# A change to a kernel

A Trainium2 kernel in raw Bass. Each change is traced through the code before it is run; then its result is given, and at the end why.

## The inputs

The reference program's inputs, by name, type and shape:

~~~text
x: float32 [4, 512, 512]
ctx_2048: float32 [4, 1601, 512]
g_xattn: float32 [1]
g_ffn: float32 [1]
L0_ffn_w_gate: float32 [512, 2048]
L0_ffn_w_up: float32 [512, 2048]
L0_ffn_w_down: float32 [2048, 512]
~~~

## The kernel

This version passes the check below. Parts that the changes do not touch are left out, as marked.

~~~python
from contextlib import ExitStack
import concourse.bass as bass
from concourse import mybir
F32 = mybir.dt.float32
F32R = mybir.dt.float32r
BF16 = mybir.dt.bfloat16
F16 = mybir.dt.float16
U32 = mybir.dt.uint32
ALU = mybir.AluOpType
ACT = mybir.ActivationFunctionType
AX = mybir.AxisListType
P = 128
HEADS = 16
HD = 32
EPS = 1e-5
MASKED = -1e30
S_BANKS = 2
M_BANKS = 3
P_RING = 8
def gated_cross_attention_ffn(nc, x, ctx_kv, g_xattn, g_ffn, w_gate, w_up, w_down, out):
    B, SQ, D = x.shape
    SK = ctx_kv.shape[1]
    INNER = w_gate.shape[1]
    QT = SQ // P
    HG = P // HD
    G = D // P
    UNITS = B * G
    KT = -(-SK // P)
    KLAST = SK - (KT - 1) * P
    SHIFT = SK - SQ
    SKP = SK + SK % 2
    SCALE = float(HD) ** -0.5
    VW = HD + 1
# ... lines 34 to 37 left out
    MASKW = P + 2
# ... lines 39 to 52 left out
    CHUNKS = [(t, a, w) for t in range(QT) for a, w in max_chunks(t)]
    NCH = len(CHUNKS)
    PER_T = [len(max_chunks(t)) for t in range(QT)]
    EXPS = 2 * KT
    GROUPS = -(-KT // 4)
    TG = GROUPS + 1
# ... lines 59 to 63 left out
    with ExitStack() as outer:
        def sem(name):
            return outer.enter_context(nc.semaphore(name))
        def keep(name, shape, dt=F32):
            return outer.enter_context(nc.sbuf_tensor(name, shape, dt))
        x_sb = keep("x_sb", [P, UNITS, QT, P])
# ... lines 70 to 122 stand in the diff
            if kind < 2:
                w = (w_gate, w_up)[kind].rearrange("(c p) n -> p c n", p=P)
                src = w[:, 2 * half:2 * half + 2, SQ * j:SQ * j + SQ]
            else:
                src = w_down[SQ * j:SQ * j + SQ, :].rearrange("(p m) d -> p m d", m=M)[:, 2 * half:2 * half + 2, :]
            sp.dma_start(dst, src).then_inc(w_loaded[q % 3], 16)
        with ExitStack() as ctx:
            def sb(name, shape, dt=F32):
                return ctx.enter_context(nc.sbuf_tensor(name, shape, dt))
            def pb(name, shape, dt=F32):
                return ctx.enter_context(nc.psum_tensor(name, shape, dt))
            kv_sb = sb("kv_sb", [P, 2, KT, P])
            v_ones = sb("v_ones", [P, 2, KT, HG, VW + 1])
            kT_hi = sb("kT_hi", [P, SKP], F32R)
            kT_lo = sb("kT_lo", [P, SKP], F32R)
            qT_hi = sb("qT_hi", [P, SQ], F32R)
            qT_lo = sb("qT_lo", [P, SQ], F32R)
            k_stack = sb("k_stack", [3 * HD + 1, 4 * 2, SKP], F32R)
            q_stack = sb("q_stack", [3 * HD + 1, 4 * 2, SQ], F32R)
            xq = sb("xq", [P, 2, QT, P])
            probs = sb("probs", [P, P_RING, SQ])
            oT = sb("oT", [64 + VW, 2, SQ])
            ident_b = sb("ident_b", [P, P], BF16)
            mask_k = sb("mask_k", [P, MASKW], BF16)
            mask_q = sb("mask_q", [P, P], BF16)
            mean_u = sb("mean_u", [P, UNITS, QT])
            rstd_u = sb("rstd_u", [P, UNITS, QT])
            max_part = sb("max_part", [P, 2, 2, NCH])
# ... lines 151 to 157 stand in the diff
            ps_max = [pb(f"ps_max{i}", [P, 512]) for i in range(M_BANKS)]
            ps_s = [pb(f"ps_s{i}", [P, 512]) for i in range(S_BANKS)]
            ps_o = pb("ps_o", [P, 512])
            ps_t = pb("ps_t", [P, 512])
            ps_m = pb("ps_m", [P, 512])
            consts_zero = sem("consts_zero")
# ... lines 164 to 167 left out
            unit_stats = sem("unit_stats")
            xq_ready = sem("xq_ready")
            t_ready = sem("t_ready")
            hi_ready = sem("hi_ready")
            lo_ready = sem("lo_ready")
            stack_loaded = [sem(f"stack_loaded{i}") for i in range(4)]
            scan_loaded = sem("scan_loaded")
            scan_read = sem("scan_read")
            amax_ready = sem("amax_ready")
# ... lines 177 to 179 left out
            max_read = sem("max_read")
# ... lines 181 to 183 left out
            s_ready = sem("s_ready")
            exp_done = sem("exp_done")
            pv_done = sem("pv_done")
# ... lines 187 to 192 left out
            def all_periods(eng, period):
                period(0, 0, True, 2)
                with eng.Fori(0, LOOPS) as it:
                    for c in range(1, 4):
                        period(it, c, True, 2)
# ... lines 198 to 207 stand in the diff
                return n * p + last + 1 + M_BANKS
# ... lines 209 to 214 left out
            def _(sp):
# ... lines 216 to 218 left out
                def load_kv(b, g, par):
# ... lines 220 to 223 left out
                    sp.dma_start(kv_sb[0:KLAST, par, KT - 1, :], src[(KT - 1) * P:SK, :]
                                 ).then_inc(kv_loaded[par], 16)
                def load_x(b):
                    for g in range(G):
# ... lines 228 to 234 stand in the diff
                        sp.dma_start(w_raw[:, i, :], src[n]).then_inc(scan_loaded, 16)
                def fill_stacks(v, par, r):
# ... lines 237 to 261 left out
                def period(it, c, more, left):
                    par, r = c // 2, c % 2
# ... lines 264 to 270 stand in the diff
                        if c == 1:
                            load_kv((it + 1) // 2, 2 * ((it + 1) % 2) + 1, 1)
                        else:
# ... lines 274 to 280 stand in the diff
            @block.gpsimd
# ... lines 282 to 293 stand in the diff
                                       base=0, pattern=[[-1, P]], channel_multiplier=1)
                pool.affine_select(out=mask_k[:, :], in_=mask_k[:, :], compare_op=ALU.is_gt, fill=MASKED,
# ... lines 296 to 301 stand in the diff
                        pool.wait_ge(pv_done, 2 * EXPS * (v - 1) + P_RING)
                    pool.sem_inc(pool_passed, 1)
                    pool.tensor_copy(v_ones[:, par, 0:KT - 1, :, 0:HD],
                                     kv_sb[:, par, 0:KT - 1, :].rearrange("p t (h d) -> p t h d", h=HG)
                                     ).then_inc(v_ready, 1)
# ... lines 307 to 312 stand in the diff
                    if c == 0 or (c == 2 and more):
                        copy_v(2 * it + par + 1, it + 1 + par, 1 - par)
# ... lines 315 to 318 left out
            @block.scalar
# ... lines 320 to 335 stand in the diff
                                   ACT.Copy).then_inc(row_copied, 1)
                def copy_o(p, c):
                    act.wait_ge(pv_done, EXPS * (p + 1) + P_RING)
                    act.wait_ge(ot_ready, p + 1)
# ... lines 340 to 364 stand in the diff
                                copy_o(p - 1, (c + 3) % 4)
# ... lines 366 to 376 left out
            def _(dve):
# ... lines 378 to 406 stand in the diff
                    dve.wait_ge(max_scored, 2 * NCH * p + i + 1)
                    dve.tensor_reduce(max_part[:, c % 2, hh, n:n + 1], ps_max[i % M_BANKS][:, 0:CHUNKS[n][2]],
                                      AX.X, ALU.max).then_inc(max_read, 1)
# ... lines 410 to 418 left out
                def add_attention(p, c, u):
# ... lines 420 to 423 left out
                    for hh in range(2):
                        last = dve.scalar_tensor_tensor(
                            att[:, :, hh, :], o[:, :, 64 * hh:64 * hh + HD], tanhs[:, 0:1],
                            den_inv[:, :, hh:hh + 1].to_broadcast([P, QT, HD]), ALU.mult, ALU.mult)
                    last.then_inc(tail_chain, 1)
                    dve.wait_ge(tail_chain, 2 * p + 2)
# ... lines 430 to 455 stand in the diff
                    dve.wait_ge(scale_chain, 1)
# ... lines 457 to 462 left out
                    dve.reciprocal(w_scale[:, :], inv_scale[:, :]).then_inc(scale_chain, 1)
# ... lines 464 to 476 stand in the diff
                        for chunk in chunks_at(p, c, kt, left):
                            read_max(*chunk)
                        if kt == 2:
                            prev = 2 * it - 1 if c == 0 else 2 * it + (c - 1) // 2
                            if not (isinstance(p, int) and p == 0):
# ... lines 482 to 489 stand in the diff
            def _(pe):
                pe.sem_inc(pv_done, P_RING)
                pe.sem_inc(ot_ready, 2)
# ... lines 493 to 509 stand in the diff
                    t, a, w = CHUNKS[n]
                    bank = ps_max[i % M_BANKS]
                    pe.wait_ge(max_read, max_reads_before(p, i))
# ... lines 513 to 519 left out
                def max_row(p, c, hh):
                    pe.wait_ge(neg_ready, 2 * (p + 1))
                    for t in range(QT):
# ... lines 523 to 537 stand in the diff
                    K, q0, e = key_rows(kt), q_start(kt), 2 * kt + hh
                    pe.wait_ge(exp_done, EXPS * p + e + 1 + S_BANKS)
# ... lines 540 to 546 left out
                def turn_o(p, c):
# ... lines 548 to 551 left out
                    last.then_inc(ot_ready, 1)
                for i in range(TG):
                    turn(0, 1, 0, i)
# ... lines 555 to 565 stand in the diff
                    first = isinstance(p, int) and p == 0
                    if left == 2:
                        if first:
                            pe.wait_ge(stack_loaded[1], 16 * STACK_DMAS)
                        else:
                            pe.wait_ge(stack_loaded[(c + 2) % 4], 16 * STACK_DMAS * (it + 1 + c // 2))
                    for kt in range(KT):
                        chunks = chunks_at(p, c, kt, left)
# ... lines 574 to 585 stand in the diff
                            turn_o(p - 1, (c + 3) % 4)
# ... lines 587 to 608 left out
        with ExitStack() as ctx:
            def sb(name, shape, dt=F32):
                return ctx.enter_context(nc.sbuf_tensor(name, shape, dt))
# ... lines 612 to 618 left out
            xn = sb("xn", [P, QT, G, P])
            xT_hi = sb("xT_hi", [P, G, SQ], F16)
            xT_lo = sb("xT_lo", [P, G, SQ], F16)
# ... lines 622 to 636 left out
            factors = sem("factors")
            xn_ready = sem("xn_ready")
            xt_turned = sem("xt_turned")
            xt_hi_ready = sem("xt_hi_ready")
            xt_lo_ready = sem("xt_lo_ready")
# ... lines 642 to 644 left out
            silu_ready = sem("silu_ready")
            hid_ready = sem("hid_ready")
# ... lines 647 to 654 left out
            y_ready = sem("y_ready")
# ... lines 656 to 662 stand in the diff
                return kind, *(w[:, j, 2 * half:2 * half + 2, :] for w in (wd_hi, wd_lo))
            def raw(q):
# ... lines 665 to 675 stand in the diff
                    load_piece(sp, q)
# ... lines 677 to 686 left out
            def _(act):
                def split(q):
# ... lines 689 to 703 stand in the diff
                        s = i % 2
                        act.wait_ge(gate_ready, n + 1)
                        if not (first and i < 2):
# ... lines 707 to 715 stand in the diff
                        act.activation(mag[:, i % M, :], hid[:, s, :], ACT.Abs).then_inc(mag_ready, 1)
                        act.activation(hid_hi[:, i % M, :], hid[:, s, :], ACT.Copy).then_inc(hid_hi_ready, 1)
# ... lines 718 to 739 stand in the diff
                    dve.scalar_tensor_tensor(lo, raw(q), w_scale[:, kind:kind + 1], hi, ALU.mult, ALU.subtract
                                             ).then_inc(w_rest, 1)
                def select(k):
                    dve.wait_ge(mag_ready, M * (k + 1))
                    dve.tensor_tensor(beats[:, 0:3, :], mag[:, 0:3, :], mag[:, 1:4, :], ALU.is_ge)
                    dve.tensor_tensor(beats[:, 3:5, :], mag[:, 0:2, :], mag[:, 2:4, :], ALU.is_ge)
                    dve.tensor_tensor(beats[:, 5, :], mag[:, 0, :], mag[:, 3, :], ALU.is_ge
                                      ).then_inc(beats_ready, 1)
                    dve.wait_ge(beats_ready, k + 1)
                    dve.tensor_tensor(wins[:, 0:2, :], beats[:, 0:2, :], beats[:, 3:5, :], ALU.add)
                    dve.tensor_tensor(wins[:, 2, :], beats[:, 2, :], beats[:, 3, :], ALU.subtract)
                    dve.tensor_tensor(wins[:, 3, :], beats[:, 2, :], beats[:, 4, :], ALU.add
                                      ).then_inc(wins_ready, 1)
                    dve.wait_ge(wins_ready, 3 * k + 1)
                    dve.tensor_tensor(wins[:, 1:3, :], wins[:, 1:3, :], beats[:, 0:2, :], ALU.subtract)
                    dve.tensor_tensor(wins[:, 0, :], wins[:, 0, :], beats[:, 5, :], ALU.add)
                    dve.tensor_tensor(wins[:, 3, :], wins[:, 3, :], beats[:, 5, :], ALU.add
                                      ).then_inc(wins_ready, 1)
                    dve.wait_ge(wins_ready, 3 * k + 2)
                    for m, (least, op) in enumerate(((1.5, ALU.is_gt), (0.5, ALU.is_gt), (-0.5, ALU.is_gt),
                                                     (1.5, ALU.is_lt))):
                        last = dve.tensor_scalar(wins[:, m, :], wins[:, m, :], least, None, op)
                    last.then_inc(wins_ready, 1)
                    dve.wait_ge(wins_ready, 3 * k + 3)
                    dve.wait_ge(hid_lo_ready, M * (k + 1))
                    if not (isinstance(k, int) and k == 0):
                        dve.wait_ge(kept_used, k)
# ... lines 767 to 788 stand in the diff
                        s = i % 2
                        dve.wait_ge(tanh_done, n + 1)
                        dve.scalar_tensor_tensor(silu[:, s, :], silu[:, s, :], 1.0, ps_g[s][:, :],
                                                 ALU.add, ALU.mult).then_inc(silu_ready, 1)
                        dve.wait_ge(silu_ready, n + 1)
                        dve.wait_ge(up_ready, n + 1)
                        if not (first and i < 2):
# ... lines 796 to 816 stand in the diff
                                  0.5 / (X_SCALE * X_SCALE * HID_SCALE), ALU.mult, ALU.mult).then_inc(factors, 1)
# ... lines 818 to 835 stand in the diff
                                last = pe.matmul(ps_d[t][:, :], a[:, m, rows], w[:, j, m, :],
                                                 start=(j == 0 and m == 0 and n == 0),
                                                 stop=(j == JB - 1 and m == M - 1 and n == 2))
                        if j == JB - 1:
                            last.then_inc(down_ready, 1)
                        elif t == QT - 1:
# ... lines 842 to 881 stand in the diff
def kernel(**inputs):
# ... lines 883 to 897 left out
~~~

## The check

Each version is built for the chip and then run in the instruction-level simulator with its race detector on. The run must end, and the outputs must be finite and agree with the reference within bounds. A version can fail by a data race, a semaphore race, a deadlock, NaN or inf, wrong values, a read of memory that it has not written, or a refusal by the build. The simulator fills memory that was never written with NaN and refuses most reads of bytes that still belong to an earlier tile.

## Change 1, to the kernel above

~~~diff
--- before.py
+++ after.py
@@ -70,53 +70,59 @@
         ident = keep("ident", [P, P])
         gates = keep("gates", [P, 2])
         tanhs = keep("tanhs", [P, 2])
-        stats = keep("stats", [P, B * QT, 6])
-        mv = keep("mv", [P, B * QT, 2])
-        var = keep("var", [P, B * QT])
-        root = keep("root", [P, B * QT])
-        rstd = keep("rstd", [P, B * QT])
-        tmp_s = keep("tmp_s", [P, B * QT])
+        stats = keep("stats", [P, QT, 6])
+        mv = keep("mv", [P, QT, 2])
+        var = keep("var", [P, QT])
+        root = keep("root", [P, QT])
+        tmp_s = keep("tmp_s", [P, QT])
+        mean = keep("mean", [P, B, QT])
+        rstd = keep("rstd", [P, B, QT])
         w_raw = keep("w_raw", [P, 3, SCAN])
         inv_scale = keep("inv_scale", [P, 3])
         w_scale = keep("w_scale", [P, 3])
         w_loaded = [sem(f"w_loaded{i}") for i in range(3)]
         ln_chain = sem("ln_chain")
-        root_ready = sem("root_ready")
+        rstd_ready = sem("rstd_ready")
         gates_loaded = sem("gates_loaded")
         tanh_ready = sem("tanh_ready")
         x_loaded = [sem("x_loaded_first"), sem("x_loaded_rest")]
         sp_passed = sem("sp_passed")
         pool_passed = sem("pool_passed")
-        def norm_stats(dve, turn, b0, b1):
-            done = [turn * 8]
-            n0, n1 = QT * b0, QT * b1
-            s = slice(n0, n1)
+        dve_passed = sem("dve_passed")
+        NORM_LINKS = 14
+        def norm_stats(dve, turn, b):
+            done = [NORM_LINKS * turn]
+            v, y, t = (w[:, :] for w in (var, root, tmp_s))
             def link(ins):
                 ins.then_inc(ln_chain, 1)
                 done[0] += 1
                 dve.wait_ge(ln_chain, done[0])
-            for n in range(n0, n1):
-                last = dve.bn_stats(stats[:, n, :], x_sb[:, G * (n // QT):G * (n // QT) + G, n % QT, :])
+            for n in range(QT):
+                xs = x_sb[:, :, n, :].rearrange("p (b g) d -> p b g d", b=B)[:, b]
+                last = dve.bn_stats(stats[:, n, :], xs)
             link(last)
-            for n in range(n0, n1):
+            dve.sem_inc(dve_passed, 1)
+            for n in range(QT):
                 last = dve.bn_aggr(mv[:, n, :], stats[:, n, :])
             link(last)
-            link(dve.tensor_scalar(var[:, s], mv[:, s, 1], EPS, None, ALU.add))
-            dve.wait_ge(root_ready, turn + 1)
-            link(dve.reciprocal(rstd[:, s], root[:, s]))
-            link(dve.tensor_tensor(tmp_s[:, s], rstd[:, s], rstd[:, s], ALU.mult))
-            link(dve.scalar_tensor_tensor(tmp_s[:, s], tmp_s[:, s], -0.5, var[:, s], ALU.mult, ALU.mult))
-            link(dve.scalar_tensor_tensor(root[:, s], tmp_s[:, s], 1.5, rstd[:, s], ALU.add, ALU.mult))
-            link(dve.tensor_copy(rstd[:, s], root[:, s]))
-        def norm_root(act, turn, b0, b1):
-            act.wait_ge(ln_chain, 8 * turn + 3)
-            act.activation(root[:, QT * b0:QT * b1], var[:, QT * b0:QT * b1], ACT.Sqrt).then_inc(root_ready, 1)
+            dve.tensor_copy(mean[:, b, :], mv[:, :, 0])
+            link(dve.tensor_scalar(v, mv[:, :, 1], EPS, None, ALU.add))
+            link(dve.reciprocal(t, v))
+            link(dve.tensor_scalar(t.bitcast(U32), t.bitcast(U32), 1, None, ALU.logical_shift_right))
+            link(dve.tensor_scalar(y, t, 0.97 * 2.0 ** 63.5, None, ALU.mult))
+            for step in range(3):
+                link(dve.tensor_tensor(t, y, y, ALU.mult))
+                link(dve.scalar_tensor_tensor(t, t, -0.5, v, ALU.mult, ALU.mult))
+                if step < 2:
+                    link(dve.scalar_tensor_tensor(y, t, 1.5, y, ALU.add, ALU.mult))
+            dve.scalar_tensor_tensor(rstd[:, b, :], t, 1.5, y, ALU.add, ALU.mult).then_inc(rstd_ready, 1)
         JB = INNER // SQ
         M = 4
         PIECES = 6 * JB
+        ORDER = [(0, 0), (0, 1), *((j - k // 2, k) for j in range(1, JB) for k in range(3)), (JB - 1, 2)]
         w_rest = sem("w_rest")
         def load_piece(sp, q):
-            j, kind, half = q // 6, q % 6 // 2, q % 2
+            j, kind, half = *ORDER[q // 2], q % 2
             if q >= 3:
                 sp.wait_ge(w_rest, q - 2)
             dst = w_raw[:, q % 3, :].rearrange("p (a n) -> p a n", a=2)
@@ -151,7 +157,7 @@
             neg_max = sb("neg_max", [P, 2, 2, QT], BF16)
             den_inv = sb("den_inv", [P, QT, 2])
             att = sb("att", [P, QT, 2, HD])
-            amax_part = sb("amax_part", [P, 3, 8])
+            amax_part = sb("amax_part", [P, 3, 8, 1])
             amax = sb("amax", [P, 3])
             amax_all = sb("amax_all", [P, 3])
             pow2 = sb("pow2", [P, 3])
@@ -198,10 +204,17 @@
                     period(it + 1, 0, True, 2)
                 for c in range(1, 4):
                     period(LOOPS, c, False, 3 - c)
+            CUTS = [0, 2, 4, 5, 8, 11, 14, 17, 19, 21, 23, 24, 25, 26]
             def chunks_at(p, c, kt, left):
                 if isinstance(p, int) and p == 0:
                     return [(1 + i // (2 * NCH), 1 + i // (2 * NCH), i % (2 * NCH)) for i in range(4 * kt, 4 * kt + 4)]
-                return [(p + 2, (c + 2) % 4, i) for i in (2 * kt, 2 * kt + 1)] if left == 2 else []
+                return [(p + 2, (c + 2) % 4, i) for i in range(CUTS[kt], CUTS[kt + 1])] if left == 2 else []
+            def score_bank(kt, hh, left):
+                return ps_s[hh] if left == 2 or kt % 2 == 0 else ps_max[hh]
+            START_BANKS = [ps_t, ps_m, ps_s[0], ps_s[1], ps_t]
+            START_CHUNKS = {14: 0, 17: 1, 20: 2, 22: 3, 24: 4}
+            def turn_bank(v, i):
+                return START_BANKS[i] if isinstance(v, int) and v < 2 else ps_t
             def max_reads_before(p, i):
                 n = 2 * NCH
                 last = i - M_BANKS if i >= M_BANKS else (n - 1 - (n - 1 - i) % M_BANKS) - n
@@ -228,7 +241,7 @@
                         sp.dma_start(x_sb[:, b * G + g, :, :], x_v[:, b, g]).then_inc(x_loaded[min(b, 1)], 16)
                 def scan_weights(n):
                     if not (isinstance(n, int) and n == 0):
-                        sp.wait_ge(scan_read, n)
+                        sp.wait_ge(scan_read, 3 * n)
                         sp.sem_inc(sp_passed, 1)
                     for i, w in enumerate((w_gate, w_up, w_down)):
                         src = w.rearrange("a n -> (a n)").rearrange("(p n k) -> n p k", p=P, k=SCAN)
@@ -264,7 +277,7 @@
                     u = 2 * it + par
                     if r == 0 and (more or c == 0):
                         fill_stacks(u + 1, 1 - par, 1)
-                    if c == 0:
+                    if c == 1:
                         scan_weights(it)
                     if r == 1 and more:
                         free_kv(u + 1)
@@ -274,7 +287,7 @@
                             load_kv(((it + 2) // 2) % B, 2 * ((it + 2) % 2), 0)
                         fill_stacks(u + 2, par, 0)
                 all_periods(sp, period)
-                sp.wait_ge(scan_read, 8)
+                sp.wait_ge(scan_read, 24)
                 for q in range(3):
                     load_piece(sp, q)
                 sp.wait_ge(kv_loaded[0], 32 * (UNITS // 2 + 1))
@@ -282,12 +295,10 @@
             def _(pool):
                 pool.memset(ident[:, :], 0.0)
                 pool.memset(ident_b[:, :], 0.0)
-                pool.memset(mask_k[:, :], 0.0)
-                pool.memset(mask_q[:, :], 0.0)
-                pool.memset(v_ones[:, :, :, :, :], 1.0)
                 pool.memset(kT_hi[:, SK:SKP].bitcast(F32), 0.0)
                 pool.memset(kT_lo[:, SK:SKP].bitcast(F32), 0.0)
-                pool.memset(oT[:, :, :], 0.0).then_inc(consts_zero, 1)
+                pool.memset(mask_k[:, :], 0.0)
+                pool.memset(mask_q[:, :], 0.0).then_inc(consts_zero, 1)
                 pool.wait_ge(consts_zero, 1)
                 for m in (ident, ident_b):
                     pool.affine_select(out=m[:, :], in_=m[:, :], compare_op=ALU.not_equal, fill=1.0,
@@ -296,6 +307,8 @@
                                    base=0, pattern=[[1, MASKW]], channel_multiplier=-1)
                 pool.affine_select(out=mask_q[:, :], in_=mask_q[:, :], compare_op=ALU.is_gt, fill=MASKED,
                                    base=0, pattern=[[-1, P]], channel_multiplier=1).then_inc(consts_ready, 1)
+                pool.memset(v_ones[:, :, :, :, :], 1.0)
+                pool.memset(oT[:, :, :], 0.0).then_inc(consts_zero, 1)
                 def copy_v(v, loads, par):
                     pool.wait_ge(kv_loaded[par], 32 * loads)
                     if not (isinstance(v, int) and v < 2):
@@ -307,6 +320,7 @@
                     pool.tensor_copy(v_ones[0:KLAST, par, KT - 1, :, 0:HD],
                                      kv_sb[0:KLAST, par, KT - 1, :].rearrange("p (h d) -> p h d", h=HG)
                                      ).then_inc(v_ready, 1)
+                pool.wait_ge(consts_zero, 2)
                 copy_v(0, 1, 0)
                 def period(it, c, more, left):
                     par = c // 2
@@ -320,16 +334,15 @@
             def _(act):
                 act.sem_inc(exp_done, S_BANKS)
                 act.sem_inc(o_copied, 1)
-                norm_root(act, 0, 0, 1)
                 act.wait_ge(gates_loaded, 32)
                 act.activation(tanhs[:, :], gates[:, :], ACT.Tanh).then_inc(tanh_ready, 1)
                 def round_hi(v, i):
                     act.wait_ge(t_ready, TG * v + i + 1)
                     if i < GROUPS:
                         w = min(512, SK - 512 * i)
-                        act.activation(kT_hi[:, 512 * i:512 * i + w], ps_t[:, 0:w], ACT.Copy).then_inc(hi_ready, 1)
+                        act.activation(kT_hi[:, 512 * i:512 * i + w], turn_bank(v, i)[:, 0:w], ACT.Copy).then_inc(hi_ready, 1)
                     else:
-                        act.activation(qT_hi[:, :], ps_t[:, :], ACT.Copy).then_inc(hi_ready, 1)
+                        act.activation(qT_hi[:, :], turn_bank(v, i)[:, :], ACT.Copy).then_inc(hi_ready, 1)
                 def copy_row(p, c, hh):
                     act.wait_ge(row_ready, 2 * p + hh + 1)
                     act.activation(q_stack[3 * HD:3 * HD + 1, 2 * c + hh, :], ps_m[3 * HD:3 * HD + 1, :],
@@ -340,25 +353,22 @@
                     act.activation(oT[:, c % 2, :], ps_o[0:64 + VW, :], ACT.Copy).then_inc(o_copied, 1)
                 for i in range(TG):
                     round_hi(0, i)
-                for hh in range(2):
-                    copy_row(0, 0, hh)
                 for i in (0, 1):
                     act.wait_ge(stack_loaded[i], 16 * STACK_DMAS)
                 for i in range(TG):
                     round_hi(1, i)
-                norm_root(act, 1, 1, B)
+                for hh in range(2):
+                    copy_row(0, 0, hh)
                 def period(it, c, more, left):
                     p = 4 * it + c
                     u = 2 * it + c // 2
-                    if c == 2 and not more:
-                        norm_root(act, 2, 0, B - 1)
                     for kt in range(KT):
                         K, w = key_rows(kt), SQ - q_start(kt)
                         for hh in range(2):
                             e = 2 * kt + hh
                             act.wait_ge(s_ready, EXPS * p + e + 1)
                             act.wait_ge(pv_done, EXPS * p + e + 1)
-                            act.activation(probs[0:K, (EXPS * c + e) % P_RING, 0:w], ps_s[hh][0:K, 0:w],
+                            act.activation(probs[0:K, (EXPS * c + e) % P_RING, 0:w], score_bank(kt, hh, left)[0:K, 0:w],
                                            ACT.Exp, scale=SCALE).then_inc(exp_done, 1)
                         if kt == 0:
                             if not (isinstance(p, int) and p == 0):
@@ -378,29 +388,27 @@
                 dve.sem_inc(max_read, M_BANKS)
                 dve.memset(ps_o[:, :], 0.0)
                 dve.memset(k_stack[3 * HD:3 * HD + 1, :, :].bitcast(F32), 1.0).then_inc(ones_row, 1)
-                def unit_norms(turn, b0, b1):
-                    for dst, src in ((mean_u, mv[:, :, 0]), (rstd_u, rstd[:, :])):
+                def unit_norms(turn, b):
+                    dve.wait_ge(rstd_ready, turn + 1)
+                    for dst, src in ((mean_u, mean), (rstd_u, rstd)):
                         dve.tensor_copy(
-                            dst[:, :, :].rearrange("p (b g) t -> p b g t", b=B)[:, b0:b1],
-                            src.rearrange("p (b t) -> p b t", b=B)[:, b0:b1].unsqueeze(2).to_broadcast(
-                                [P, b1 - b0, G, QT])).then_inc(unit_stats, 1)
-                    dve.wait_ge(unit_stats, 2 * (turn + 1))
-                dve.wait_ge(x_loaded[0], 16 * G)
-                norm_stats(dve, 0, 0, 1)
-                unit_norms(0, 0, 1)
-                def norm_q(u, par):
-                    for t in range(QT):
-                        last = dve.tensor_scalar(xq[:, par, t, :], x_sb[:, u, t, :], mean_u[:, u, t:t + 1],
-                                                 rstd_u[:, u, t:t + 1], ALU.subtract, ALU.mult)
-                    last.then_inc(xq_ready, 1)
+                            dst[:, :, :].rearrange("p (b g) t -> p b g t", b=B)[:, b],
+                            src[:, b, :].unsqueeze(1).to_broadcast([P, G, QT])
+                            ).then_inc(unit_stats, 1)
+                def norm_q(v, par, tiles):
+                    for t in tiles:
+                        last = dve.tensor_scalar(xq[:, par, t, :], x_sb[:, v, t, :], mean_u[:, v, t:t + 1],
+                                                 rstd_u[:, v, t:t + 1], ALU.subtract, ALU.mult)
+                    if QT - 1 in tiles:
+                        last.then_inc(xq_ready, 1)
                 def rest_lo(v, i):
                     dve.wait_ge(hi_ready, TG * v + i + 1)
                     if i < GROUPS:
                         s = slice(512 * i, min(SK, 512 * i + 512))
-                        dve.tensor_tensor(kT_lo[:, s], ps_t[:, 0:s.stop - s.start], kT_hi[:, s].bitcast(F32),
+                        dve.tensor_tensor(kT_lo[:, s], turn_bank(v, i)[:, 0:s.stop - s.start], kT_hi[:, s].bitcast(F32),
                                           ALU.subtract).then_inc(lo_ready, 1)
                     else:
-                        dve.tensor_tensor(qT_lo[:, :], ps_t[:, :], qT_hi[:, :].bitcast(F32),
+                        dve.tensor_tensor(qT_lo[:, :], turn_bank(v, i)[:, :], qT_hi[:, :].bitcast(F32),
                                           ALU.subtract).then_inc(lo_ready, 1)
                 def read_max(p, c, i):
                     hh, n = i // NCH, i % NCH
@@ -430,26 +438,30 @@
                     xs = x_sb[:, u, :, 64 * (c % 2):64 * (c % 2) + 64]
                     dve.tensor_tensor(xs, xs, att[:, :, :, :].rearrange("p t h d -> p t (h d)"),
                                       ALU.add).then_inc(x_added, 1)
-                norm_q(0, 0)
-                for i in range(TG):
+                for i in range(GROUPS):
                     rest_lo(0, i)
+                dve.wait_ge(x_loaded[0], 16 * G)
+                norm_stats(dve, 0, 0)
+                unit_norms(0, 0)
+                dve.wait_ge(unit_stats, 2)
+                norm_q(0, 0, range(QT))
+                rest_lo(0, GROUPS)
                 for i in range(2 * NCH):
                     read_max(0, 0, i)
+                    if i < QT:
+                        norm_q(1, 1, (i,))
+                    if i in START_CHUNKS:
+                        rest_lo(1, START_CHUNKS[i])
                 join_max(0, 0)
-                norm_q(1, 1)
-                for i in range(TG):
-                    rest_lo(1, i)
-                dve.wait_ge(x_loaded[1], 16 * G * (B - 1))
-                norm_stats(dve, 1, 1, B)
-                unit_norms(1, 1, B)
                 dve.wait_ge(tanh_ready, 1)
-                def read_scan(n):
+                NORM_STEPS = [4, 6, 7, 9]
+                def read_scan(n, i):
                     dve.wait_ge(scan_loaded, 48 * (n + 1))
-                    dve.tensor_reduce(amax_part[:, :, n], w_raw[:, :, :], AX.X, ALU.max,
+                    dve.tensor_reduce(amax_part[:, i, n, :], w_raw[:, i, :], AX.X, ALU.max,
                                       apply_absolute_value=True).then_inc(scan_read, 1)
                 def join_scans():
-                    dve.wait_ge(scan_read, 8)
-                    dve.tensor_reduce(amax[:, :], amax_part[:, :, :], AX.X, ALU.max).then_inc(amax_ready, 1)
+                    dve.wait_ge(scan_read, 24)
+                    dve.tensor_reduce(amax[:, :], amax_part[:, :, :, 0], AX.X, ALU.max).then_inc(amax_ready, 1)
                 def weight_scales():
                     dve.wait_ge(amax_shared, 1)
                     dve.tensor_scalar(amax[:, :], amax_all[:, :], 1e-30, None, ALU.max).then_inc(scale_chain, 1)
@@ -464,13 +476,11 @@
                 def period(it, c, more, left):
                     p = 4 * it + c
                     u = 2 * it + c // 2
-                    if c % 2 == 1 and more:
-                        norm_q(u + 2, c // 2)
-                    if c == 1 and not more:
+                    if c == 2 and not more:
                         join_scans()
-                    if c == 2 and not more:
+                    if c == 3 and not more:
                         weight_scales()
-                        norm_stats(dve, 2, 0, B - 1)
+                        norm_stats(dve, LOOPS + 1, B - 2)
                     for kt in range(KT):
                         if left and kt == join_step(p):
                             join_max(p + 1, (c + 1) % 4)
@@ -482,8 +492,16 @@
                                 add_attention(p - 1, (c + 3) % 4, prev)
                         if more and kt in TURN_STEPS[c % 2]:
                             rest_lo(u + 2, TURN_STEPS[c % 2][kt])
-                        if c == 0 and kt == 8:
-                            read_scan(it)
+                        if c % 2 == 0 and more and kt in NORM_STEPS:
+                            if kt == NORM_STEPS[0]:
+                                dve.wait_ge(unit_stats, 2 * ((it + 1) // 2 + 1) if not isinstance(it, int) else 2)
+                            norm_q((u + 2) % UNITS, c // 2, (NORM_STEPS.index(kt),))
+                        if c == 1 and kt in (6, 8, 10):
+                            read_scan(it, (6, 8, 10).index(kt))
+                        if c == 3 and more and kt == 8:
+                            dve.wait_ge(x_loaded[1], 16 * G * (B - 1))
+                            norm_stats(dve, it + 1, (it + 1) % B)
+                            unit_norms(it + 1, (it + 1) % B)
                 all_periods(dve, period)
                 add_attention(4 * LOOPS + 3, 3, 2 * LOOPS + 1)
             @block.tensor
@@ -493,17 +511,21 @@
                 pe.wait_ge(consts_ready, 1)
                 pe.wait_ge(ones_row, 1)
                 def turn(v, loads, par, i):
-                    pe.wait_ge(lo_ready, TG * v + i)
+                    bank = turn_bank(v, i)
+                    if not (isinstance(v, int) and v < 2):
+                        pe.wait_ge(lo_ready, TG * v + i)
+                    elif i == TG - 1 or v == 1:
+                        pe.wait_ge(lo_ready, TG * v + 1 if i == TG - 1 else TG)
                     if i < GROUPS:
                         pe.wait_ge(kv_loaded[par], 32 * loads)
                         for t in range(4 * i, min(KT, 4 * i + 4)):
                             K = key_rows(t)
-                            last = pe.transpose(ps_t[:, P * (t % 4):P * (t % 4) + K], kv_sb[0:K, par, t, :],
+                            last = pe.transpose(bank[:, P * (t % 4):P * (t % 4) + K], kv_sb[0:K, par, t, :],
                                                 ident[0:K, 0:K])
                     else:
                         pe.wait_ge(xq_ready, v + 1)
                         for t in range(QT):
-                            last = pe.transpose(ps_t[:, P * t:P * t + P], xq[:, par, t, :], ident[:, :])
+                            last = pe.transpose(bank[:, P * t:P * t + P], xq[:, par, t, :], ident[:, :])
                     last.then_inc(t_ready, 1)
                 def score_max(p, c, i):
                     hh, n = i // NCH, i % NCH
@@ -523,15 +545,22 @@
                         last = pe.matmul(ps_m[3 * HD:3 * HD + 1, P * t:P * t + P], neg_max[:, c % 2, hh, t:t + 1],
                                          ident_b[:, :], start=True, stop=True)
                     last.then_inc(row_ready, 1)
-                def score(p, c, kt, hh):
+                def score(p, c, kt, hh, left):
                     K, q0, slot = key_rows(kt), q_start(kt), 2 * c + hh
-                    pe.wait_ge(exp_done, EXPS * p + 2 * kt + hh + 1)
+                    bank = score_bank(kt, hh, left)
+                    e = 2 * kt + hh
+                    if left == 2 or (left == 1 and e < 4):
+                        pe.wait_ge(exp_done, EXPS * p + e + 1)
+                        if left == 1 and e == 2:
+                            pe.wait_ge(max_read, 8 * NCH * (LOOPS + 1) + M_BANKS)
+                    else:
+                        pe.wait_ge(exp_done, EXPS * p + e - 1)
                     d = diagonal(kt)
-                    last = pe.matmul(ps_s[hh][0:K, 0:SQ - q0], k_stack[:, slot, P * kt:P * kt + K],
+                    last = pe.matmul(bank[0:K, 0:SQ - q0], k_stack[:, slot, P * kt:P * kt + K],
                                      q_stack[:, slot, q0:SQ], start=True, stop=True)
                     if d:
                         m0, w = d
-                        last = pe.matmul(ps_s[hh][0:K, 0:w], ident_b[0:K, 0:K], mask_k[0:K, m0:m0 + w],
+                        last = pe.matmul(bank[0:K, 0:w], ident_b[0:K, 0:K], mask_k[0:K, m0:m0 + w],
                                          start=False, stop=True, skip_group_check=True)
                     last.then_inc(s_ready, 1)
                 def values(p, c, kt, hh, unit=None):
@@ -555,11 +584,12 @@
                 pe.wait_ge(stack_loaded[0], 16 * STACK_DMAS)
                 for i in range(2 * NCH):
                     score_max(0, 0, i)
+                    if i in START_CHUNKS:
+                        turn(1, 1, 1, START_CHUNKS[i])
+                pe.wait_ge(lo_ready, 2 * TG)
                 max_row(0, 0, 0)
                 pe.wait_ge(row_copied, 1)
                 max_row(0, 0, 1)
-                for i in range(TG):
-                    turn(1, 1, 1, i)
                 def period(it, c, more, left):
                     p = 4 * it + c
                     u = 2 * it + c // 2
@@ -574,12 +604,12 @@
                         half = len(chunks) // 2
                         if kt == 0:
                             pe.wait_ge(row_copied, 2 * (p + 1))
-                        score(p, c, kt, 0)
+                        score(p, c, kt, 0, left)
                         for chunk in chunks[:half]:
                             if first and chunk[0] == 2 and chunk[2] == 0:
                                 pe.wait_ge(stack_loaded[2], 16 * STACK_DMAS)
                             score_max(*chunk)
-                        score(p, c, kt, 1)
+                        score(p, c, kt, 1, left)
                         if more and kt in TURN_STEPS[c % 2]:
                             turn(u + 2, it + 2, c // 2, TURN_STEPS[c % 2][kt])
                         if kt == 2 and not first:
@@ -656,7 +686,7 @@
             y_stored = sem("y_stored")
             block = ctx.enter_context(nc.Block())
             def weights_of(q):
-                j, kind, half = q // 6, q % 6 // 2, q % 2
+                j, kind, half = *ORDER[q // 2], q % 2
                 if kind < 2:
                     hi, lo = ((wg_hi, wg_lo), (wu_hi, wu_lo))[kind]
                     return kind, *(w[:, 2 * half:2 * half + 2, SQ * j:SQ * j + SQ] for w in (hi, lo))
@@ -665,11 +695,16 @@
                 return w_raw[:, q % 3, :].rearrange("p (a n) -> p a n", a=2)
             def pieces_after(i):
                 j, m = i // M, i % M
-                return range(6 * (j + 1) + 2 * m, 6 * (j + 1) + 2 * m + 2) if m < 3 and j + 1 < JB else ()
+                q = 4 + 6 * j + 2 * (m - 1)
+                return range(q, q + 2) if m < 3 and 4 <= q < PIECES else ()
             def all_batches(eng, batch):
-                batch(0, True)
-                with eng.Fori(1, B) as b:
-                    batch(b, False)
+                batch(0)
+                with eng.Fori(1, B - 1) as b:
+                    batch(b)
+                batch(B - 1)
+            def is_batch(b, n):
+                return isinstance(b, int) and b == n
+            XT_BANKS = [ps_g[0], ps_u[0], ps_g[1], ps_u[1]]
             @block.sync
             def _(sp):
                 for q in range(3, PIECES):
@@ -689,15 +724,21 @@
                     kind, hi, _lo = weights_of(q)
                     act.wait_ge(w_loaded[q % 3], 16 * (q // 3 + 1))
                     act.activation(hi, raw(q), ACT.Copy, scale=w_scale[:, kind:kind + 1]).then_inc(w_round, 1)
-                def batch(b, first):
+                def turned_hi(b):
                     for c in range(G):
                         act.wait_ge(xt_turned, G * b + c + 1)
-                        if c == 0 and not first:
+                        if c == 0 and not is_batch(b, 0):
                             act.wait_ge(up_ready, IT * b)
-                        act.activation(xT_hi[:, c, :], ps_g[c % 2][:, :], ACT.Copy, scale=X_SCALE
+                        act.activation(xT_hi[:, c, :], XT_BANKS[c][:, :], ACT.Copy, scale=X_SCALE
                                        ).then_inc(xt_hi_ready, 1)
+                def batch(b):
+                    first = is_batch(b, 0)
                     if first:
-                        split(3)
+                        for q in (0, 1):
+                            split(q)
+                        turned_hi(0)
+                        for q in (2, 3):
+                            split(q)
                         act.wait_ge(factors, 2)
                     for i in range(IT):
                         n = IT * b + i
@@ -707,9 +748,6 @@
                             act.wait_ge(hid_ready, n - 1)
                         act.activation(silu[:, s, :], ps_g[s][:, :], ACT.Tanh, scale=tanh_scale[:, 0:1]
                                        ).then_inc(tanh_done, 1)
-                        if first and i == 0:
-                            for q in (4, 5):
-                                split(q)
                         act.wait_ge(hid_ready, n + 1)
                         if i % M == 0 and not (first and i == 0):
                             act.wait_ge(kept_ready, JB * b + i // M)
@@ -718,22 +756,23 @@
                         if first:
                             for q in pieces_after(i):
                                 split(q)
-                for q in range(3):
-                    split(q)
-                norm_root(act, 3, B - 1, B)
+                    if not is_batch(b, B - 1):
+                        turned_hi(b + 1)
                 all_batches(act, batch)
             @block.vector
             def _(dve):
-                def norm_tokens(b):
-                    if not isinstance(b, int):
+                def norm_tokens(b, tiles):
+                    if 0 in tiles and not is_batch(b, 0):
                         dve.wait_ge(xt_turned, G * b)
-                    for t in range(QT):
-                        last = dve.tensor_scalar(xn[:, t, :, :],
-                                                 x_sb[:, :, t, :].rearrange("p (b g) d -> p b g d", b=B)[:, b],
-                                                 mv[:, :, 0].rearrange("p (b t) -> p b t", b=B)[:, b, t:t + 1],
-                                                 rstd[:, :].rearrange("p (b t) -> p b t", b=B)[:, b, t:t + 1],
-                                                 ALU.subtract, ALU.mult)
-                    last.then_inc(xn_ready, 1)
+                    for t in tiles:
+                        dve.tensor_scalar(xn[:, t, :, :],
+                                          x_sb[:, :, t, :].rearrange("p (b g) d -> p b g d", b=B)[:, b],
+                                          mean[:, b, t:t + 1], rstd[:, b, t:t + 1], ALU.subtract, ALU.mult).then_inc(xn_ready, 1)
+                def turned_lo(b):
+                    for c in range(G):
+                        dve.wait_ge(xt_hi_ready, G * b + c + 1)
+                        dve.scalar_tensor_tensor(xT_lo[:, c, :], XT_BANKS[c][:, :], X_SCALE, xT_hi[:, c, :],
+                                                 ALU.mult, ALU.subtract).then_inc(xt_lo_ready, 1)
                 def split(q):
                     kind, hi, lo = weights_of(q)
                     dve.wait_ge(w_round, q + 1)
@@ -767,22 +806,20 @@
                     dve.tensor_tensor(kept_hi[:, :, :], hid_hi[:, :, :], wins[:, :, :], ALU.mult)
                     dve.tensor_tensor(kept_lo[:, :, :], hid_lo[:, :, :], wins[:, :, :], ALU.mult
                                       ).then_inc(kept_ready, 1)
-                def add_down(b):
-                    for t in range(QT):
+                def add_down(b, tiles):
+                    for t in tiles:
                         dve.wait_ge(down_ready, QT * b + t + 1)
                         xv = x_sb[:, :, t, :].rearrange("p (b g) d -> p b g d", b=B)[:, b]
                         dve.scalar_tensor_tensor(xv, ps_d[t][:, :].rearrange("p (g d) -> p g d", g=G),
                                                  out_scale[:, 0:1], xv, ALU.mult, ALU.add).then_inc(y_ready, 1)
-                def batch(b, first):
-                    if not first:
-                        norm_tokens(b)
-                        select(JB * b - 1)
-                    for c in range(G):
-                        dve.wait_ge(xt_hi_ready, G * b + c + 1)
-                        dve.scalar_tensor_tensor(xT_lo[:, c, :], ps_g[c % 2][:, :], X_SCALE, xT_hi[:, c, :],
-                                                 ALU.mult, ALU.subtract).then_inc(xt_lo_ready, 1)
+                def batch(b):
+                    first = is_batch(b, 0)
                     if first:
-                        for q in range(4):
+                        norm_tokens(0, range(QT))
+                        for q in (0, 1):
+                            split(q)
+                        turned_lo(0)
+                        for q in (2, 3):
                             split(q)
                     for i in range(IT):
                         n = IT * b + i
@@ -796,21 +833,25 @@
                             dve.wait_ge(hid_lo_ready, n - 1)
                         dve.scalar_tensor_tensor(hid[:, s, :], silu[:, s, :], HID_SCALE, ps_u[s][:, :],
                                                  ALU.mult, ALU.mult).then_inc(hid_ready, 1)
-                        if first and i == 0:
-                            for q in (4, 5):
-                                split(q)
                         dve.wait_ge(hid_hi_ready, n + 1)
                         dve.tensor_tensor(hid_lo[:, i % M, :], hid[:, s, :], hid_hi[:, i % M, :],
                                           ALU.subtract).then_inc(hid_lo_ready, 1)
                         if first:
                             for q in pieces_after(i):
                                 split(q)
-                        if i % M == M - 1 and i < IT - 1:
+                        if first and i == STATS_TILE:
+                            norm_stats(dve, LOOPS + 2, B - 1)
+                        if not first and i in ADD_TILES:
+                            add_down(b - 1, ADD_TILES[i])
+                        if not is_batch(b, B - 1) and i in NORM_TILES:
+                            norm_tokens(b + 1, NORM_TILES[i])
+                        if i == IT - 1 and not is_batch(b, B - 1):
+                            turned_lo(b + 1)
+                        if i % M == M - 1:
                             select(JB * b + i // M)
-                        if i == M and not first:
-                            add_down(b - 1)
-                norm_tokens(0)
-                norm_stats(dve, 3, B - 1, B)
+                STATS_TILE = 10
+                ADD_TILES = {2: (0, 1), 4: (2,), 5: (3,)}
+                NORM_TILES = {12: (0, 1), 13: (2, 3)}
                 dve.tensor_scalar(tanh_scale[:, :], inv_scale[:, 0:1], 0.5 / X_SCALE, None, ALU.mult
                                   ).then_inc(factors, 1)
                 dve.tensor_scalar(out_scale[:, :], inv_scale[:, 0:1], inv_scale[:, 1:2],
@@ -818,18 +859,19 @@
                 dve.wait_ge(factors, 2)
                 dve.tensor_scalar(out_scale[:, :], out_scale[:, :], inv_scale[:, 2:3], tanhs[:, 1:2],
                                   ALU.mult, ALU.mult).then_inc(factors, 1)
+                dve.wait_ge(factors, 3)
                 all_batches(dve, batch)
-                select(JB * B - 1)
-                dve.wait_ge(factors, 3)
-                add_down(B - 1)
+                add_down(B - 1, range(QT))
             @block.tensor
             def _(pe):
-                def down(b, j):
+                def down(b, j, behind=None):
                     k = JB * b + j
                     pe.wait_ge(kept_ready, k + 1)
-                    if j == 0 and not (isinstance(b, int) and b == 0):
+                    if j == 0 and not is_batch(b, 0):
                         pe.wait_ge(y_ready, QT * b)
                     for t in range(QT):
+                        if t == 2 and behind:
+                            behind()
                         rows = slice(P * t, P * t + P)
                         for m in range(M):
                             for n, (a, w) in enumerate(((kept_hi, wd_hi), (kept_hi, wd_lo), (kept_lo, wd_hi))):
@@ -842,40 +884,45 @@
                             last.then_inc(kept_used, 1)
                     if j == JB - 1:
                         pe.sem_inc(kept_used, 1)
-                def batch(b, first):
-                    pe.wait_ge(xn_ready, b + 1)
+                def turn_x(b):
+                    pe.wait_ge(xn_ready, QT * (b + 1))
                     for c in range(G):
-                        if c < 2:
-                            if not first:
-                                pe.wait_ge(silu_ready, IT * b)
-                        else:
-                            pe.wait_ge(xt_lo_ready, G * b + c - 1)
+                        if not is_batch(b, 0):
+                            pe.wait_ge(hid_ready if c % 2 else silu_ready, IT * b - 1 + c // 2)
                         for t in range(QT):
-                            last = pe.transpose(ps_g[c % 2][:, P * t:P * t + P], xn[:, t, c, :], ident[:, :])
+                            last = pe.transpose(XT_BANKS[c][:, P * t:P * t + P], xn[:, t, c, :], ident[:, :])
                         last.then_inc(xt_turned, 1)
-                    if not first:
-                        down(b - 1, JB - 1)
+                def batch(b):
+                    first = is_batch(b, 0)
+                    if first:
+                        turn_x(0)
                     pe.wait_ge(xt_lo_ready, G * (b + 1))
                     for i in range(IT):
                         j, m = i // M, i % M
                         n = IT * b + i
                         s = i % 2
                         if first and m == 0:
-                            pe.wait_ge(w_rest, 6 * j + 4)
+                            pe.wait_ge(w_rest, 6 * j + 2 - (2 if j else 0))
                         for w_hi, w_lo, bank, read, ready in ((wg_hi, wg_lo, ps_g[s], silu_ready, gate_ready),
                                                               (wu_hi, wu_lo, ps_u[s], hid_ready, up_ready)):
                             if not (first and i < 2):
                                 pe.wait_ge(read, n - 1)
+                            if first and m == 0 and bank is ps_u[0]:
+                                pe.wait_ge(w_rest, 6 * j + 4 - (2 if j else 0))
                             cols = slice(SQ * j + m, SQ * j + SQ, M)
                             for c in range(G):
                                 for k, (w, xx) in enumerate(((w_hi, xT_hi), (w_hi, xT_lo), (w_lo, xT_hi))):
                                     last = pe.matmul(bank[:, :], w[:, c, cols], xx[:, c, :],
                                                      start=c == 0 and k == 0, stop=c == G - 1 and k == 2)
                             last.then_inc(ready, 1)
+                        if i == 1 and not first:
+                            pe.wait_ge(w_rest, PIECES)
+                            down(b - 1, JB - 1)
                         if m == M - 1 and j > 0:
                             if first:
-                                pe.wait_ge(w_rest, 6 * j)
-                            down(b, j - 1)
+                                pe.wait_ge(w_rest, 6 * j + 4)
+                            last_block = j == JB - 1 and not is_batch(b, B - 1)
+                            down(b, j - 1, (lambda: turn_x(b + 1)) if last_block else None)
                 all_batches(pe, batch)
                 down(B - 1, JB - 1)
 _INS = ["x", "ctx_2048", "g_xattn", "g_ffn", "L0_ffn_w_gate", "L0_ffn_w_up", "L0_ffn_w_down"]
~~~

### Trace

1. The diff, hunk by hunk.
 - Norm stats: now per batch; ACT Sqrt becomes a DVE bit shift plus Newton; `NORM_LINKS` 14; new `mean`, `rstd_ready`, `dve_passed`.
 - Weights: `ORDER` permutes the pieces.
 - `amax_part` is 4-D.
 - `CUTS`, `score_bank`, `START_BANKS`, `START_CHUNKS`, `turn_bank` are new.
 - SP: the scan moves to c == 1, with 3 `scan_read` per load.
 - Pool: memset order, and a second `consts_zero`.
 - ACT: `norm_root` gone, `copy_row` moved, Exp reads `score_bank`.
 - DVE: start-up order, `norm_q` spread over kt, `read_scan` in thirds, stats at c == 3.
 - PE: turns use several banks; `score` gets new waits.
 - FFN: `XT_BANKS`, piece order, `turn_x` behind `down`, `add_down` and `norm_tokens` by tile.

2. Sizes. `CUTS` has 14 entries and ends at 26, so KT = 13, EXPS = 26, NCH = 13; TG = 5. Eight scans give LOOPS = 7, UNITS = 16, B = 4. FFN tiles 10 to 13 and the piece order fit JB = 4, IT = 16, PIECES = 24.

3. Does `norm_stats` count 14? bn_stats 1, bn_aggr 2, var 3, reciprocal 4, shift 5, scale 6, then 3 + 3 + 2 = 14. Turns are 0, 1 to 7, 8, 9, consecutive. The shifted reciprocal times 2^63.5 is 0 to 6 % high, 0.97 centres it near 3 %, and three Newton steps take that below 1e-6. The arithmetic closes.

4. Which stats survive? In the loop, b = (it+1)%4. Batch 0 is redone at it = 3 and batch 1 at it = 4, p = 19, after units 4 to 7 are added. Batch 2 at it = 5 is early but is redone by turn 8; batch 3 by turn 9 in FFN tile 10. `norm_q` for units 4, 8, 12 comes at it = 1, 3, 5 and waits `unit_stats` 4, 6, 8, which turns 1, 2, 3 supply. At it = 7, c = 0 the index 16 wraps to unit 0, an unused but initialised result, and its wait of 10 is met.

5. Start-up banks. v = 0 uses ps_t, ps_m, ps_s[0], ps_s[1]; i = 4 returns to ps_t behind `lo_ready` 1. v = 1 waits 5, and 6 for i = 4. Can the order hang? DVE at chunk 14 waits on `round_hi(1, 0)`. ACT waits there for stacks 0 and 1 and for PE's turn, issued after chunk 14. PE's turn needs only kv and `lo_ready` 5. xq for unit 1 is complete at i = 3. Before `max_row` touches ps_m, PE waits `lo_ready` 10, and ACT's `copy_row` comes after its rounding. No cycle.

6. Pool. `copy_v` follows `consts_zero` 2, so the v_ones fill precedes its copies. ACT's first oT write waits `pv_done`, which depends on values that need V. Closed.

7. Scan. Load `it` waits `scan_read` 3·it; three reads per load reach 24 at it = 7. The reductions read [P, n] into [P, 1], and the join reads [P, 3, 8]. Closed.

8. `CUTS` sums to 26 chunks per period, in order on PE and DVE; the three-bank wait is by chunk number, so uneven cuts only stall.

9. `score_bank`. exp_done starts at 2. With wait 26p+e+1, exp e-2 is finished. With wait 26p+e-1, only exp e-4 is finished.
 - left 2: two banks, first wait. Right.
 - left 1 (p = 30): e = 0, 1 use ps_s and take the first wait. e = 2 adds `max_read` 8·13·8 + 3 = 835, equal to 32·26 + 3, so ps_max is free. e = 4 uses ps_s[0], last used by e = 0; exp 0 is done. Middle trip e = 12, kt = 6: last user e = 8, done.
 - last trip of p = 30: kt = 12 is even, so e = 24, 25 use ps_s[0], ps_s[1].

10. Does the four-bank distance hold across the boundary to p = 31, left 0? kt = 0 is even as well, so e = 0 writes ps_s[0], whose last reader is exp 24 of p = 30, two exps back. The `else` branch waits exp_done 26·31 - 1 = 805. exp_done is 2 + 26·30 + e + 1 after exp e of p = 30: exp 22 gives 805, exp 24 gives 807. So this wait passes while ACT may still have exps 23 and 24 to do. e = 1 waits 806, met by exp 23, while ps_s[1] is still to be read by exp 25.

11. Does another printed wait cover it? `row_copied` 2·32 at kt == 0 is ACT's copy of row 31. Its place in ACT's period 30 stands in lines left out; nothing printed puts it behind exp 24. `pv_done` is not waited by `score`. The P·V call sites are also left out. ACT copies o of p-1 only after the exps of kt 0 in period p, which suits a value product one step behind the scores; that would cover exp 23, not 24. The stack wait stands under left == 2 only. The PE queue gives no order against ACT. The Trainium skill's PSUM page says that a TensorE write and a ScalarE read on one bank and quadrant at once raise `PSUM_COLLISION`, and that the guard must be by bank.

12. The left 1 branch, by contrast, keeps the two-exp distance for e = 0, 1; the left 0 branch does not, though KT is odd there too. For e = 2, ps_max[0] was last read by exp 22, four back, so later trips are covered.

13. FFN pieces. `ORDER` gives 12 pairs. Gate j waits 2, 6, 12, 18; up 4, 8, 14, 20. Pairs (1,0), (2,0), (3,0) end at pieces 5, 11, 17, matching. Downs wait 10, 16, 22, then 24, matching (0,2), (1,2), (2,2), (3,2). `pieces_after` yields 4 to 23 in order and each is split before its consumer.

14. `turn_x(b+1)` waits silu_ready 16(b+1)-1 for ps_g[0] and 16(b+1) for ps_g[1], and hid_ready likewise for ps_u. These are tiles 14 and 15, already issued. xn is ready from tiles 12 and 13. `select` for the last block waits on `kept_used` from the down that follows on PE, whose turn needs nothing from that select. `down(b, 0)` at tile 7 waits y_ready, supplied by tiles 2, 4 and 5. No cycle, no early overwrite.

15. Weighing. Everything but step 10 closes. In step 10 PE may write ps_s[0] and ps_s[1] for p = 31 before the exps of kt 12 of p = 30 read them, and no printed wait orders the pairs. An unseen place for `copy_row` after the last exps could still close it. The forecast is a race on a PSUM score bank at the start of the last period.

Verdict before the run: it fails with a data race (chance of passing: 42 in 100).

### Result

The version failed with a data race.

~~~text
PsumBankConflict: PSUM bank conflict (core 0): Activation READ(ps_s0) and the earlier PE WRITE(ps_s0) both use PSUM bank 3, partitions 0-31, and nothing orders them: the earlier instruction is PE instruction #3669 and engine Activation is only synchronized with PE instructions through #3664.
Prior Instruction I-4784 :  PE Matmult wait:S[exp_done]>=805 out=[dt.float32@ps_s0_set:[[512, 128], [1, 512]]] in=[dt.float32r@q_stack_set+3072:[[4096, 97], [1, 512]], dt.float32r@k_stack_set+9612:[[12816, 97], [1, 128]]] start_tensor_calc=True stop_tensor_calc=True tile_size=(128, 128) tile_position=(0, 0)  update:S[s_ready]++1
Current Instruction I-1368 : ACT Activation wait:S[pv_done]>=805 out=[dt.float32@probs_set+2048:[[4096, 65], [1, 66]]] in=[dt.float32@ps_s0_set:[[512, 65], [1, 66]], 0, 0.1767766952966369, 0] func=ActivationFunctionType.Exp  update:S[exp_done]++1
~~~

## Trying a fix

Step 10 found this fault. PE #3669, with `wait:S[exp_done]>=805`, is `score(31, 3, 0, 0, 0)`; the Activation with `S[pv_done]>=805` is exp 24 of p = 30, still reading `ps_s0`. The `else` wait `e - 1` needs a repair for e = 0 and 1.

~~~diff
--- before.py
+++ after.py
@@ -550,5 +550,5 @@
                     bank = score_bank(kt, hh, left)
                     e = 2 * kt + hh
-                    if left == 2 or (left == 1 and e < 4):
+                    if left == 2 or e < 2 or (left == 1 and e < 4):
                         pe.wait_ge(exp_done, EXPS * p + e + 1)
                         if left == 1 and e == 2:
~~~

For p = 31 the waits of e = 0 and 1 become 807 and 808, which exps 24 and 25 of p = 30 supply. The scores e = 2 and 3 then follow exps 22 and 23, and e = 4 follows exp 0, so the four-bank distance holds afterwards. The exps need only value products far behind, so a deadlock is unlikely. The rewritten feed-forward part could still hide a second fault, though its printed counts close. Chance of passing: 85 in 100.

The patched version passed the check.

The run confirms that waits of 807 and 808 cure the race at this join; the patched version was not run on a chip. The places of the value products on PE stand in lines left out, so that the longer waits cause no deadlock rests on this run. `e < 2` changes only p = 31, since the first two scores at `left` 2 and 1 already took the first wait. It gives up the looser wait for those two scores, though `ps_max` is free by then; `score_bank` is the other place to mend.

## Why change 1 failed

The rule is the code's own semaphore arithmetic: a score may reuse a bank only behind the exp that last read it. Before the change every score used `ps_s[hh]` and waited `EXPS * p + 2 * kt + hh + 1`, two exps back, across periods too. The PSUM page makes it real harm: a write and a read at once on a bank and quadrant collide, and here an early write also replaces scores not yet read.

The trace in hindsight. The forecast was right, by the true cause, and step 10 decided it. Step 12 is false in "`ps_max[0]` was last read by exp 22, four back": e = 2 of p = 31 is number 28 counted from p = 30, so six back; its wait still covers it.

Step 11 rested on left-out lines for `copy_row` and the value calls, and guessed a value product one step behind. The message's "nothing orders them" settles the doubt. The run of the patched version showed no second fault.

To carry over. When a change alternates buffers by step parity and loosens the reuse wait to match, trace the join between two periods: with an odd step count the parity repeats there and the reuse distance falls, here from four exps to two, and the wait must still reach the last reader.
